# A change to a kernel

A Trainium2 kernel in raw Bass. Each change is traced through the code before it is run; then its result is given, and at the end why.

## The inputs

From the reference program:

~~~python
kernel_name = 'mk_adj_preln_d1_adj_256_a09931'
_drawn_inputs = setup_inputs
def setup_inputs(seed: int = 0):
    np.random.seed(seed)
    _w = jnp.asarray
    def _rec_inputs():
        import jax
        import jax.numpy as jnp
        _gk = jax.random.key(seed)
        x = -0.0006008 + 1.001 * jax.random.normal(jax.random.fold_in(_gk, 1), (8192, 256), jnp.float32)
        _a = jax.random.bernoulli(jax.random.fold_in(_gk, 2), 0.000488281, (8192, 8192))
        adj = _a.astype(jnp.int32)
        return x, adj
    x, adj = _rec_inputs()
    def _L0_gnn_setup():
        import jax, jax.numpy as jnp
        import numpy as np
        N, D_IN, D_OUT = (10000, 256, 256)
        key = jax.random.key(seed)
        k1, k2, k3, k4 = jax.random.split(key, 4)
        def xavier(k, shape, gain=1.414):
            fan_in, fan_out = (shape[0], shape[1])
            bound = gain * np.sqrt(6.0 / (fan_in + fan_out))
            return jax.random.uniform(k, shape, jnp.float32, -bound, bound)
        return {'input': jax.random.normal(k1, (N, D_IN), jnp.float32), 'adj': jax.random.randint(k2, (N, N), 0, 2, jnp.int32), 'M': N, 'W': xavier(k3, (D_IN, D_OUT)), 'b': jnp.zeros((D_OUT,), jnp.float32), 'a': xavier(k4, (D_OUT, 1))}
    _L0_gnn_all = _L0_gnn_setup()
    _L0_gnn_in = {k: v for k, v in _L0_gnn_all.items() if k in ('W', 'b', 'a', )}
    del _L0_gnn_all
    return {
        "x": x,
        "adj": adj,
        "L0_gnn_W": _L0_gnn_in["W"],
        "L0_gnn_b": _L0_gnn_in["b"],
        "L0_gnn_a": _L0_gnn_in["a"],
    }
def setup_inputs(seed=0):
    import zlib
    import numpy as np
    out = dict(_drawn_inputs(seed))
    spreads = {'L0_gnn_b': (0.0, 0.547)}
    factors = {}
    for name, (base, spread) in spreads.items():
        noise = np.random.default_rng([zlib.crc32(name.encode()), seed]).standard_normal(out[name].shape)
        drawn = base * np.exp(spread * noise) if base else spread * noise
        out[name] = jnp.asarray(drawn.astype(out[name].dtype))
    for name, factor in factors.items():
        out[name] = (out[name] * factor).astype(out[name].dtype)
    return out
~~~

## The kernel

This version passes the check below. Parts that the changes do not touch are left out, as marked.

~~~python
import concourse.bass as bass
from concourse import mybir
from contextlib import ExitStack
def gnn_layer(nc: bass.Bass, x: bass.AP, adj: bass.AP, W: bass.AP, b: bass.AP, a: bass.AP, out: bass.AP):
    f32, bf16, i32, u32 = mybir.dt.float32, mybir.dt.bfloat16, mybir.dt.int32, mybir.dt.uint32
    ALU, ACT, AX = mybir.AluOpType, mybir.ActivationFunctionType, mybir.AxisListType
    P = 128
    N, D = x.shape
    T = N // P
    DK = D // P
    HALF = N // 2
    NBLK = 8
    BW = N // NBLK
    BANK = 512
    NB = BW // BANK
    NCH = 4
# ... lines 17 to 23 stand in the diff
    NBATCH = T // BATCH
    QUAD = 4
    LAG = 2 * NBATCH
    GB = 8
    EXPMASK, MANT, EBIAS = 0x7F800000, 23, 127
    table = nc.dram_tensor("table", (N, TW), f32, kind="Internal").ap()
    erow = nc.dram_tensor("erow", (T, P), f32, kind="Internal").ap()
    x_b = x.rearrange("(n i p) d -> n p i d", p=P, i=BATCH)
# ... lines 32 to 36 left out
    with ExitStack() as ctx:
        def sb(name, shape, dt):
            return ctx.enter_context(nc.sbuf_tensor(name, shape, dt))
        def ps(name, shape, dt=f32):
            return ctx.enter_context(nc.psum_tensor(name, shape, dt))
        def sem(name):
            return ctx.enter_context(nc.semaphore(name))
        ident = sb("ident", [P, P], f32)
        shifts = sb("shifts", [P, NBLK, P], bf16)
        ones = sb("ones", [P, P], f32)
        base = sb("base", [P, NCH, 8], f32)
        w_sb = sb("w_sb", [P, DK, D], f32)
        bias = sb("bias", [P, D], f32)
# ... lines 50 to 53 left out
        deg = sb("deg", [P, T], f32)
        found = sb("found", [P, T], f32)
        vals = sb("vals", [P, 2, NF], f32)
        pos = sb("pos", [P, NF], u32)
        expo = sb("expo", [P, 2, NF], i32)
        col = sb("col", [P, NF], f32)
        key = sb("key", [P, 2, NF], f32)
# ... lines 61 to 80 stand in the diff
        var = sb("var", [P, BATCH], f32)
        std = sb("std", [P, BATCH], f32)
        rstd = sb("rstd", [P, BATCH], f32)
        nmr = sb("nmr", [P, BATCH], f32)
        h = sb("h", [P, 2, D], f32)
        hT = sb("hT", [P, 2, D], f32)
        zb = sb("zb", [P, 2, D], f32)
        th = sb("th", [P, 2, D], f32)
        junk = sb("junk", [P, D], f32)
        stage = sb("stage", [P, 2, QUAD, TW], f32)
        hsum = sb("hsum", [P, 2, QUAD], f32)
# ... lines 92 to 98 stand in the diff
        tlist = sb("tlist", [1, T], f32)
        tiles = sb("tiles", [1, T], i32)
        nflag = sb("nflag", [1, 1], f32)
# ... lines 102 to 110 stand in the diff
        x_in = [sem(f"x_in{p}") for p in range(2)]
        var_ready = sem("var_ready")
# ... lines 113 to 116 left out
        hT_ready = [sem(f"hT_ready{p}") for p in range(2)]
        z_psum = [sem(f"z_psum{p}") for p in range(2)]
        z_staged = [sem(f"z_staged{p}") for p in range(2)]
# ... lines 120 to 124 left out
        stage_free = [sem(f"stage_free{p}") for p in range(2)]
        adj_in = [[sem(f"adj_in{p}{i}") for i in range(2)] for p in range(2)]
# ... lines 127 to 139 stand in the diff
        lost_ready = sem("lost_ready")
        lost_psum = sem("lost_psum")
        list_ready = sem("list_ready")
        et_psum = sem("et_psum")
# ... lines 144 to 148 left out
        g_table = [sem(f"g_table{p}") for p in range(2)]
        g_nmax = sem("g_nmax")
        g_w = sem("g_w")
# ... lines 152 to 156 left out
        g_out = sem("g_out")
        g_stored = sem("g_stored")
# ... lines 159 to 187 stand in the diff
            return (k, 0) if par == 1 else (k - 1, 1)
        @block.sync
        def _(sp):
            sp.dma_start(w_sb[:, :, :], W.rearrange("(k p) d -> p k d", p=P)).then_inc(params_in, 16)
            sp.dma_start(bias[:, :], b.partition_broadcast(P)).then_inc(params_in, 16)
            sp.dma_start(avec[:, :], a.rearrange("d o -> (o d)").partition_broadcast(P)).then_inc(params_in, 16)
            with sp.Fori(0, T // 2) as k:
                for par in range(2):
                    for i in range(2):
                        sp.wait_ge(adj_free[par][i], free(k))
# ... lines 198 to 202 left out
            with sp.If(count > 0):
                for par in range(2):
                    sp.wait_ge(ot_out[par], 16 * (T // 2))
# ... lines 206 to 208 left out
                sp.sem_inc(g_stored, 1)
                with sp.Fori(0, count) as r:
                    tile = sp.value_load(tiles[0:1, bass.ds(r, 1)], min_val=0, max_val=T - 1)
                    sp.wait_ge(g_stored, free(r))
# ... lines 213 to 219 stand in the diff
                    sp.wait_ge(g_ot, r + 1)
                    sp.dma_start(out[bass.ds(tile * P, P), :], ot[:, 0, :]).then_inc(g_out, 16)
                    sp.wait_ge(g_out, 16 * (r + 1))
                    sp.sem_inc(g_stored, 1)
        @block.gpsimd
        def _(pool):
            for q in range(2):
# ... lines 227 to 243 stand in the diff
                                        channel_multiplier=1).then_inc(consts, 1)
            for n in range(NBATCH):
                for q in range(BATCH // QUAD):
                    g = n * (BATCH // QUAD) + q
                    pool.wait_ge(staged, g + 1)
                    pool.dma_start(table_q[g], stage[:, g % 2, :, :]).then_inc(stored, 16)
                    pool.wait_ge(stored, 16 * (g + 1))
                    pool.sem_inc(stage_free[g % 2], 1)
# ... lines 252 to 271 stand in the diff
        @block.scalar
        def _(act):
# ... lines 274 to 281 stand in the diff
                                         accum_out=halfdeg[:, i, bass.ds(2 * k + par, 1)])\
                      .then_inc(adj_free[par][i], 1)
            def relu(d, bp, hf, j):
# ... lines 285 to 291 stand in the diff
                m, u, q = 4 * (4 * d + 2 * bp + hf) + j // 2, j % 2, j // 4
# ... lines 293 to 299 stand in the diff
                act.wait_ge(dotted[u], free(m))
                nc.scalar.activation(th[:, u, :], zb[:, u, :], ACT.Tanh,
                                     accum_out=hsum[:, q, j % 4:j % 4 + 1]).then_inc(th_ready[u], 1)
            for u in range(2):
                act.sem_inc(h_ready[u], 1)
                act.sem_inc(z_staged[u], 1)
                act.sem_inc(th_ready[u], 1)
            with act.Fori(0, NBATCH // 2) as d:
                for bp in range(2):
# ... lines 309 to 311 left out
                    with act.Fori(0, 2) as hf:
                        relu(d, bp, hf, 0)
                        relu(d, bp, hf, 1)
                        for j in range(8):
                            stage_z(d, bp, hf, j)
                            if j + 2 < 8:
                                relu(d, bp, hf, j + 2)
# ... lines 319 to 346 stand in the diff
            count = act.value_load(ntiles[0:1, 0:1], min_val=0, max_val=T)
# ... lines 348 to 367 stand in the diff
                    for j in range(NBLK // 2):
                        for n in range(NB):
                            last = nc.tensor.matmul(packed[par][n][:, :], shifts[:, i * NBLK // 2 + j, :],
                                                    mask[:, par, i, j * BW + n * BANK:j * BW + (n + 1) * BANK],
                                                    start=(i == 0 and j == 0), stop=(i == 1 and j == NBLK // 2 - 1))
                    last.then_inc(mask_free[par][i], 1)
            def turn(d, bp, hf, j):
                m, u = 4 * (4 * d + 2 * bp + hf) + j // 2, j % 2
                pe.wait_ge(h_ready[u], ready(m))
                pe.wait_ge(hT_ready[u], free(m))
                for c in range(DK):
                    last = nc.tensor.transpose(pT[u][:, c * P:(c + 1) * P], h[:, u, c * P:(c + 1) * P], ident[:, :])
                last.then_inc(hT_psum[u], 1)
            def project(d, bp, hf, j):
                m, u = 4 * (4 * d + 2 * bp + hf) + j // 2, j % 2
# ... lines 383 to 389 stand in the diff
                for bp in range(2):
                    with pe.Fori(0, 2) as hf:
# ... lines 392 to 396 left out
                    pack(2 * d + bp, 0)
# ... lines 398 to 417 stand in the diff
                nc.tensor.transpose(pz[0][0:T, 0:P], escores[:, :], ident[:, :]).then_inc(et_psum, 1)
                with pe.Fori(0, count) as r:
# ... lines 420 to 428 stand in the diff
                        return last
                    pe.wait_ge(g_w, r + 1)
                    for q in range(NQ):
                        if q >= 2:
                            pe.wait_ge(g_wT[q % 2], NQ // 2 * r + q // 2)
                        for c in range(4):
                            last = nc.tensor.transpose(packed[q % 2][0][:, c * P:(c + 1) * P],
                                                       g_w_f[:, (4 * q + c) * P:(4 * q + c + 1) * P], ident[:, :])
                        last.then_inc(g_tr[q % 2], 1)
# ... lines 438 to 441 left out
        def _(dve):
            for par in range(2):
                dve.sem_inc(packed_free[par], 1)
# ... lines 445 to 455 stand in the diff
                chunks = [packed[par][c * CW // BANK][:, c * CW % BANK:c * CW % BANK + CW] for c in range(NCH)]
                for c in range(NCH):
                    v.max(out=vals[:, 0, 8 * c:8 * c + 8], in_=chunks[c])
                v.drain()
                for c in range(NCH):
                    last = v.max_index(out=pos[:, 8 * c:8 * c + 8], in_max=vals[:, 0, 8 * c:8 * c + 8],
                                       in_values=chunks[c])
                last.then_inc(packed_free[par], 1)
                v.tensor_single_scalar(expo[:, 0, :], vals[:, 0, :].bitcast(i32), EXPMASK, op=ALU.bitwise_and)
                v.drain()
                v.tensor_tensor(vals[:, 1, :], vals[:, 0, :], expo[:, 0, :].bitcast(f32), op=ALU.subtract)
                v.tensor_tensor(col[:, :], base[:, :, :].rearrange("p c e -> p (c e)"), pos[:, :], op=ALU.subtract)
                v.drain()
                v.tensor_single_scalar(expo[:, :, :], vals[:, :, :].bitcast(i32), MANT, op=ALU.logical_shift_right)
                v.drain()
                for o in range(2):
                    v.scalar_tensor_tensor(key[:, o, :], in0=expo[:, o, :], scalar=-float(BW), in1=col[:, :],
                                           op0=ALU.mult, op1=ALU.add)
                v.drain()
                v.scalar_tensor_tensor(key2[:, :], in0=vals[:, :, :].rearrange("p o f -> p (o f)"), scalar=0.0,
                                       in1=key[:, :, :].rearrange("p o f -> p (o f)"), op0=ALU.is_gt, op1=ALU.mult)
                v.drain()
                v.max(out=top[:, 0:8], in_=key2[:, :])
                v.drain()
                v.match_replace(out=key2[:, :], in_to_replace=top[:, 0:8], in_values=key2[:, :], imm_value=0.0)
                v.drain()
                v.max(out=top[:, 8:16], in_=key2[:, :])
# ... lines 483 to 496 stand in the diff
                dve.wait_ge(th_ready[u], free(m))
                nc.vector.tensor_tensor(zb[:, u, :], stage[:, q, j % 4, 0:D], bias[:, :],
                                        op=ALU.add).then_inc(zb_ready[u], 1)
            def dot_a(d, bp, hf, j):
                m, u, q = 4 * (4 * d + 2 * bp + hf) + j // 2, j % 2, j // 4
                dve.wait_ge(th_ready[u], ready(m))
                nc.vector.scalar_tensor_tensor(junk[:, :], in0=th[:, u, :], scalar=1.0, in1=avec[:, :],
                                               op0=ALU.mult, op1=ALU.mult,
                                               accum_out=escore[:, q, j % 4:j % 4 + 1]).then_inc(dotted[u], 1)
            def scores(d, bp, hf, q):
                nc.vector.drain()
                nc.vector.tensor_scalar(epen[:, q, :], hsum[:, q, :], 0.0, NEG, op0=ALU.is_equal, op1=ALU.mult)
# ... lines 509 to 515 stand in the diff
                    v = nc.vector
# ... lines 517 to 523 stand in the diff
                    v.tensor_tensor(var[:, :], stats[:, :, 2], stats[:, :, 5], op=ALU.add)
                    v.drain()
                    v.scalar_tensor_tensor(mdif[:, :], in0=mdif[:, :], scalar=0.25, in1=mdif[:, :],
                                           op0=ALU.mult, op1=ALU.mult)
                    v.tensor_scalar(var[:, :], var[:, :], 1.0 / D, EPS, op0=ALU.mult, op1=ALU.add)
                    v.drain()
                    v.tensor_tensor(var[:, :], var[:, :], mdif[:, :], op=ALU.add).then_inc(var_ready, 1)
                    dve.wait_ge(std_ready, 2 * d + bp + 1)
                    v.reciprocal(rstd[:, :], std[:, :])
                    v.drain()
                    v.scalar_tensor_tensor(nmr[:, :], in0=msum[:, :], scalar=-0.5, in1=rstd[:, :],
                                           op0=ALU.mult, op1=ALU.mult).then_inc(rstd_ready, 1)
                    with dve.Fori(0, 2) as hf:
                        copy_hT(d, bp, hf, 0)
                        copy_hT(d, bp, hf, 1)
                        for j in range(8):
# ... lines 540 to 543 left out
                            if j % 4 == 3:
# ... lines 545 to 603 stand in the diff
            v.drain()
            for g in range(T // 8):
                v.max(out=tlist[:, 8 * g:8 * g + 8], in_=tkey[:, :])
                v.drain()
                v.match_replace(out=tkey[:, :], in_to_replace=tlist[:, 8 * g:8 * g + 8], in_values=tkey[:, :],
                                imm_value=0.0)
                v.drain()
            v.tensor_scalar(tiles[:, :], tlist[:, :], -1.0, float(T), op0=ALU.mult, op1=ALU.add)
            v.drain().then_inc(list_ready, 1)
            dve.wait_ge(list_ready, 1)
            count = dve.value_load(ntiles[0:1, 0:1], min_val=0, max_val=T)
            with dve.If(count > 0):
                dve.wait_ge(et_psum, 1)
                v.tensor_copy(eT[:, :], pz[0][0:T, 0:P]).then_inc(et_ready, 1)
                with dve.Fori(0, count) as r:
                    dve.wait_ge(g_adj, 16 * (r + 1))
                    v.tensor_scalar(g_mask_f, g_mask_i, 0.0, NEG, op0=ALU.is_le, op1=ALU.mult)
                    v.drain()
# ... lines 622 to 635 stand in the diff
                            dve.wait_ge(g_mm[q % 2], NQ // 2 * r + q // 2)
# ... lines 637 to 643 stand in the diff
    import numpy as _np
# ... lines 645 to 656 left out
~~~

## The check

Each version is built for the chip and then run in the instruction-level simulator with its race detector on. The run must end, and the outputs must be finite and agree with the reference within bounds. A version can fail by a data race, a semaphore race, a deadlock, NaN or inf, wrong values, a read of memory that it has not written, or a refusal by the build. The simulator fills memory that was never written with NaN and refuses most reads of bytes that still belong to an earlier tile.

## Change 1, to the kernel above

~~~diff
--- before.py
+++ after.py
@@ -17,7 +17,11 @@
     CW = BW // NCH
     NF = NCH * 8
     K = 16
-    TW = D + 1
+    NG = 5
+    CAP = NG * P
+    LW = K + 2
+    TW = D + 2
+    ONE, E = D, D + 1
     NEG = -1e30
     EPS = 1e-5
     BATCH = 16
@@ -61,20 +65,35 @@
         key2 = sb("key2", [P, 2 * NF], f32)
         top = sb("top", [P, K], f32)
         junk16 = sb("junk16", [P, K], f32)
-        keys = sb("keys", [P, T, K], f32)
-        slots = sb("slots", [P, 2, K, TW], f32)
-        idx = sb("idx", [P, 2, K], u32)
-        pen = sb("pen", [P, 2, K], f32)
-        sc = sb("sc", [P, 2, K], f32)
-        rmax = sb("rmax", [P, 2, 1], f32)
-        nmax = sb("nmax", [P, 2, 1], f32)
-        wt = sb("wt", [P, 2, K], f32)
-        den = sb("den", [P, 2, 1], f32)
-        dmax = sb("dmax", [P, 2, 1], f32)
-        rden = sb("rden", [P, 2, 1], f32)
-        diag = sb("diag", [P, 2, K, P], f32)
+        lists = sb("lists", [P, T, LW], f32)
+        upto = sb("upto", [P, P], f32)
+        place = sb("place", [P, CAP], f32)
+        nth = sb("nth", [P, NG, K], f32)
+        number = sb("number", [P, NG, P], f32)
+        ends = sb("ends", [P, 1], f32)
+        begun = sb("begun", [P, CAP], f32)
+        band = sb("band", [P, 2, CAP], f32)
+        which = sb("which", [P, 2, NG, K], f32)
+        edge = sb("edge", [P, NG, K], f32)
+        ekey = sb("ekey", [P, NG], f32)
+        idx = sb("idx", [P, 2, NG], u32)
+        owner = sb("owner", [P, 2, NG], f32)
+        slots = sb("slots", [P, 2, NG, TW], f32)
+        back = sb("back", [P, 2, NG, P], f32)
+        pen = sb("pen", [P, K], f32)
+        which_e = sb("which_e", [P, 2, NG, K], f32)
+        sc = sb("sc", [P, K], f32)
+        rmax = sb("rmax", [P, 1], f32)
+        nmax = sb("nmax", [P, 1], f32)
+        arg = sb("arg", [P, NG], f32)
+        wt = sb("wt", [P, 2, NG], f32)
+        wback = sb("wback", [P, 2, NG, P], f32)
+        dmax = sb("dmax", [P, 1], f32)
+        rden = sb("rden", [P, 1], f32)
         xt = sb("xt", [P, 2, D], f32)
         ot = sb("ot", [P, 2, D], f32)
+        xb = sb("xb", [P, 2, BATCH * D], f32)
+        xrows = xb[:, :, :].rearrange("p b (i d) -> p b i d", d=D)
         stats = sb("stats", [P, BATCH, 6], f32)
         msum = sb("msum", [P, BATCH], f32)
         mdif = sb("mdif", [P, BATCH], f32)
@@ -92,7 +111,9 @@
         escore = sb("escore", [P, 2, QUAD], f32)
         epen = sb("epen", [P, 2, QUAD], f32)
         escores = sb("escores", [P, T], f32)
-        lost = sb("lost", [P, T], f32)
+        lost = sb("lost", [P, 2, T], f32)
+        tover = sb("tover", [1, T], f32)
+        den = sb("den", [P, 1], f32)
         tord = sb("tord", [1, T], f32)
         tflag = sb("tflag", [1, T], f32)
         tkey = sb("tkey", [1, T], f32)
@@ -102,9 +123,13 @@
         ntiles = sb("ntiles", [1, 1], i32)
         eT = sb("eT", [T, P], f32)
         packed = [[ps(f"packed{p}{n}", [P, BANK]) for n in range(NB)] for p in range(2)]
-        pT = [ps(f"pT{p}", [P, D]) for p in range(2)]
-        pz = [ps(f"pz{p}", [P, D]) for p in range(2)]
+        pT = [ps(f"pT{p}", [P, BANK]) for p in range(2)]
+        pz = [ps(f"pz{p}", [P, BANK]) for p in range(2)]
         acc = pT
+        found_at = pz[0][:, 0:NG * LW].rearrange("p (g w) -> p g w", w=LW)
+        es = pz[1][:, 0:K]
+        end = pz[1][:, K:K + 1]
+        nmax_at = pz[1][:, 2 * K:2 * K + NG]
         consts = sem("consts")
         gconst = sem("gconst")
         params_in = sem("params_in")
@@ -127,13 +152,22 @@
         adj_free = [[sem(f"adj_free{p}{i}") for i in range(2)] for p in range(2)]
         mask_free = [[sem(f"mask_free{p}{i}") for i in range(2)] for p in range(2)]
         packed_free = [sem(f"packed_free{p}") for p in range(2)]
-        idx_ready = [sem(f"idx_ready{p}") for p in range(2)]
-        gathering = [sem(f"gathering{p}") for p in range(2)]
+        idx_ready = sem("idx_ready")
+        gathering = sem("gathering")
         gathered = [sem(f"gathered{p}") for p in range(2)]
-        sc_ready = [sem(f"sc_ready{p}") for p in range(2)]
-        wt_ready = [sem(f"wt_ready{p}") for p in range(2)]
-        diag_ready = [sem(f"diag_ready{p}") for p in range(2)]
-        acc_ready = [sem(f"acc_ready{p}") for p in range(2)]
+        back_ready = sem("back_ready")
+        which_e_ready = sem("which_e_ready")
+        es_ready = sem("es_ready")
+        nmax_ready = sem("nmax_ready")
+        nmax_at_ready = sem("nmax_at_ready")
+        arg_ready = sem("arg_ready")
+        wt_ready = sem("wt_ready")
+        wback_ready = sem("wback_ready")
+        acc_ready = sem("acc_ready")
+        band_ready = sem("band_ready")
+        found_at_ready = sem("found_at_ready")
+        end_ready = sem("end_ready")
+        end_used = sem("end_used")
         xt_in = [sem(f"xt_in{p}") for p in range(2)]
         ot_ready = [sem(f"ot_ready{p}") for p in range(2)]
         ot_out = [sem(f"ot_out{p}") for p in range(2)]
@@ -159,29 +193,37 @@
         g_mask_i = adj_sb[:, 0, :, :].rearrange("p h c -> p (h c)")
         g_mask_f = g_mask_i.bitcast(f32)
         g_w_f = adj_sb[:, 1, :, :].rearrange("p h c -> p (h c)").bitcast(f32)
-        g_tab = [slots[:, p, 0:GB, :] for p in range(2)]
-        g_wTs = [diag[:, p, 0:4, :].rearrange("p k c -> p (k c)") for p in range(2)]
-        NG = T // GB
+        g_tab = [xb[:, p, 0:GB * TW].rearrange("p (i c) -> p i c", c=TW) for p in range(2)]
+        g_wTs = [wback[:, p, 0:4, :].rearrange("p k c -> p (k c)") for p in range(2)]
+        NL = T // GB
         NQ = T // 4
-        NCONST = 5 + NBLK
+        NCONST = 12 + NBLK
         block = ctx.enter_context(nc.Block())
-        def steps(engine, step):
-            step(0, 0, first=True)
-            step(0, 1)
-            step(1, 0)
-            step(1, 1)
-            with engine.Fori(2, (T - LAG) // 2) as k:
+        def steps(engine, step, scans):
+            full = scans // 2
+            for k in range(2):
+                for par in range(2):
+                    step(k, par, first=(k + par == 0))
+            with engine.Fori(2, full) as k:
                 step(k, 0)
                 step(k, 1)
-            with engine.Fori((T - LAG) // 2, T // 2 - 1) as k:
-                step(k, 0, scan_too=False)
-                step(k, 1, scan_too=False)
-            step(T // 2 - 1, 0, scan_too=False)
-            step(T // 2 - 1, 1, scan_too=False, last=True)
+            if scans % 2:
+                step(full, 0)
+                step(full, 1, scanning=False)
+                full += 1
+            with engine.Fori(full, T // 2 - 1) as k:
+                step(k, 0, scanning=False)
+                step(k, 1, scanning=False)
+            step(T // 2 - 1, 0, scanning=False, ahead=1)
+            step(T // 2 - 1, 1, scanning=False, ahead=0)
         def free(m):
             return m + 1
         def ready(m):
             return m + 2
+        def free2(n):
+            return n + 1
+        def ready2(n):
+            return n + 3
         def after(k, par):
             return (k, 1) if par == 0 else (k + 1, 0)
         def before(k, par):
@@ -213,7 +255,7 @@
                     sp.dma_start(g_mask_i, adj[bass.ds(tile * P, P), :]).then_inc(g_adj, 16)
                     sp.dma_start(g_w_f, erow.rearrange("t p -> (t p)").partition_broadcast(P)).then_inc(g_e, 16)
                     sp.dma_start(xt[:, 0, :], x[bass.ds(tile * P, P), :]).then_inc(g_x, 16)
-                    for g in range(NG):
+                    for g in range(NL):
                         if g >= 2:
                             sp.wait_ge(g_mm[1], NQ // 2 * r + g - 1)
                         sp.dma_start(g_tab[g % 2], table_g[g]).then_inc(g_table[g % 2], 16)
@@ -227,17 +269,28 @@
                 pool.sem_inc(stage_free[q], 1)
             nc.gpsimd.memset(ident[:, :], 0.0).then_inc(gconst, 1)
             nc.gpsimd.memset(shifts[:, :, :], 0.0).then_inc(gconst, 1)
-            nc.gpsimd.memset(slots[:, :, :, D:TW], 0.0).then_inc(consts, 1)
             for par in range(2):
-                pool.dma_start(slots[:, par, :, 0:D], x_b[par]).then_inc(x_in[par], 16)
-            nc.gpsimd.memset(ones[:, :], 1.0).then_inc(consts, 1)
+                pool.dma_start(xrows[:, par, :, :], x_b[par]).then_inc(x_in[par], 16)
+            nc.gpsimd.memset(ones[:, :], 1.0).then_inc(gconst, 1)
+            nc.gpsimd.memset(stage[:, :, :, ONE], 1.0).then_inc(consts, 1)
+            nc.gpsimd.memset(slots[:, :, :, :], 0.0).then_inc(consts, 1)
+            nc.gpsimd.iota(lists[:, :, K + 1], pattern=[[0, T]], base=1, channel_multiplier=1,
+                           allow_small_or_imprecise_dtypes=True).then_inc(consts, 1)
+            nc.gpsimd.iota(place[:, :], pattern=[[1, CAP]], base=0, channel_multiplier=0,
+                           allow_small_or_imprecise_dtypes=True).then_inc(consts, 1)
+            nc.gpsimd.iota(nth[:, :, :], pattern=[[P, NG], [-1, K]], base=0, channel_multiplier=1,
+                           allow_small_or_imprecise_dtypes=True).then_inc(consts, 1)
+            nc.gpsimd.iota(number[:, :, :], pattern=[[0, NG], [1, P]], base=1, channel_multiplier=0,
+                           allow_small_or_imprecise_dtypes=True).then_inc(consts, 1)
             nc.gpsimd.iota(base[:, :, :], pattern=[[-CW, NCH], [0, 8]], base=N + EBIAS * BW,
                            channel_multiplier=0, allow_small_or_imprecise_dtypes=True).then_inc(consts, 1)
             nc.gpsimd.iota(tord[:, :], pattern=[[-1, T]], base=T, channel_multiplier=0,
                            allow_small_or_imprecise_dtypes=True).then_inc(consts, 1)
-            pool.wait_ge(gconst, 2)
+            pool.wait_ge(gconst, 3)
             nc.gpsimd.affine_select(out=ident[:, :], in_=ident[:, :], compare_op=ALU.not_equal, fill=1.0,
                                     base=0, pattern=[[-1, P]], channel_multiplier=1).then_inc(consts, 1)
+            nc.gpsimd.affine_select(out=upto[:, :], in_=ones[:, :], compare_op=ALU.is_ge, fill=0.0,
+                                    base=0, pattern=[[1, P]], channel_multiplier=-1).then_inc(consts, 1)
             for j in range(NBLK):
                 nc.gpsimd.affine_select(out=shifts[:, j, :], in_=shifts[:, j, :], compare_op=ALU.not_equal,
                                         fill=float(2 ** j), base=0, pattern=[[-1, P]],
@@ -252,20 +305,22 @@
                 if n + 2 < NBATCH:
                     for u in range(2):
                         pool.wait_ge(h_ready[u], ready(BATCH // 2 * (n + 1) - 1))
-                    pool.dma_start(slots[:, n % 2, :, 0:D], x_b[n + 2]).then_inc(x_in[n % 2], 16)
+                    pool.dma_start(xrows[:, n % 2, :, :], x_b[n + 2]).then_inc(x_in[n % 2], 16)
             last_row = pool.alloc_register("last_row")
             pool.reg_mov(last_row, N - 1)
             def gather(k, par):
-                pool.wait_ge(idx_ready[par], k + 1)
-                pool.wait_ge(acc_ready[par], free(k))
-                pool.sem_inc(gathering[par], 1)
-                def fetch(s):
+                n = 2 * k + par
+                pool.wait_ge(idx_ready, n + 1)
+                pool.wait_ge(acc_ready, free2(n))
+                pool.sem_inc(gathering, 1)
+                for g in range(NG):
                     pool.indirect_dma_start(
-                        out=slots[:, par, s, :], out_offset=None, in_=table[:, :],
-                        in_offset=bass.IndirectOffsetOnAxis(ap=idx[:, par, s:s + 1], axis=0),
+                        out=slots[:, par, g, :], out_offset=None, in_=table[:, :],
+                        in_offset=bass.IndirectOffsetOnAxis(ap=idx[:, par, g:g + 1], axis=0),
                         bounds_check=last_row, oob_is_err=False).then_inc(gathered[par], 16)
-                for s in range(K):
-                    fetch(s)
+                nc.gpsimd.tensor_tensor(back[:, par, :, :], number[:, :, :],
+                                        owner[:, par, :].unsqueeze(2).broadcast_to([P, NG, P]),
+                                        op=ALU.is_equal).then_inc(back_ready, 1)
             with pool.Fori(0, T // 2) as k:
                 gather(k, 0)
                 gather(k, 1)
@@ -274,8 +329,8 @@
             for par in range(2):
                 for i in range(2):
                     act.sem_inc(adj_free[par][i], 1)
-            def scan(k, par):
-                for i in range(2):
+            def scan(k, par, halves=(0, 1)):
+                for i in halves:
                     act.wait_ge(adj_in[par][i], 16 * (k + 1))
                     act.wait_ge(mask_free[par][i], free(k))
                     nc.scalar.activation(mask[:, par, i, :], adj_sb[:, par, i, :], ACT.Relu,
@@ -285,7 +340,7 @@
                 m, u = 4 * (4 * d + 2 * bp + hf) + j // 2, j % 2
                 act.wait_ge(hT_psum[u], free(m))
                 i = 8 * hf + j
-                nc.scalar.activation(h[:, u, :], slots[:, bp, bass.ds(i, 1), 0:D].rearrange("p o d -> p (o d)"),
+                nc.scalar.activation(h[:, u, :], xrows[:, bp, bass.ds(i, 1), :].rearrange("p o d -> p (o d)"),
                                      ACT.Relu, scale=rstd[:, bass.ds(i, 1)],
                                      bias=nmr[:, bass.ds(i, 1)]).then_inc(h_ready[u], 1)
             def stage_z(d, bp, hf, j):
@@ -293,7 +348,7 @@
                 act.wait_ge(z_psum[u], ready(m))
                 if j % 4 == 0:
                     act.wait_ge(stage_free[q], free(4 * d + 2 * bp + hf))
-                nc.scalar.copy(stage[:, q, j % 4, 0:D], pz[u][:, :]).then_inc(z_staged[u], 1)
+                nc.scalar.copy(stage[:, q, j % 4, 0:D], pz[u][:, 0:D]).then_inc(z_staged[u], 1)
             def tanh(d, bp, hf, j):
                 m, u, q = 4 * (4 * d + 2 * bp + hf) + j // 2, j % 2, j // 4
                 act.wait_ge(zb_ready[u], ready(m))
@@ -319,28 +374,28 @@
                             tanh(d, bp, hf, j)
                     scan(2 * d + bp, 0)
                     scan(2 * d + bp, 1)
-            def exps(k, par):
-                act.wait_ge(sc_ready[par], k + 1)
-                nc.scalar.activation(wt[:, par, :], sc[:, par, :], ACT.Exp, bias=nmax[:, par, :],
-                                     accum_out=den[:, par, :]).then_inc(wt_ready[par], 1)
             def load_x(k, par):
-                act.wait_ge(ot_ready[par], free(k))
+                act.wait_ge(ot_ready, free2(2 * k + par))
                 act.dma_start(xt[:, par, :], x_t[bass.ds(2 * k + par, 1), :, :].rearrange("o p d -> (o p) d"))\
                    .then_inc(xt_in[par], 16)
             def store(k, par):
-                act.wait_ge(ot_ready[par], ready(k))
+                act.wait_ge(ot_ready, ready2(2 * k + par))
                 act.dma_start(out_t[bass.ds(2 * k + par, 1), :, :].rearrange("o p d -> (o p) d"), ot[:, par, :])\
                    .then_inc(ot_out[par], 16)
-            def step(k, par, first=False, scan_too=True, last=False):
-                load_x(k, par)
-                if scan_too:
-                    scan(k + LAG // 2, par)
-                exps(k, par)
+            def step(k, par, first=False, scanning=True, ahead=2):
+                if scanning:
+                    scan(k + LAG // 2 + 1, par, [0])
+                act.wait_ge(arg_ready, 2 * k + par + 1)
+                nc.scalar.activation(wt[:, par, :], arg[:, :], ACT.Exp).then_inc(wt_ready, 1)
+                if scanning:
+                    scan(k + LAG // 2 + 1, par, [1])
                 if not first:
                     store(*before(k, par))
-                if last:
-                    store(k, par)
-            steps(act, step)
+                load_x(k, par)
+            scan(LAG // 2, 0)
+            scan(LAG // 2, 1)
+            steps(act, step, T - LAG - 2)
+            store(T // 2 - 1, 1)
             for par in range(2):
                 act.wait_ge(ot_out[par], 16 * (T // 2))
             act.wait_ge(list_ready, 1)
@@ -348,20 +403,20 @@
             with act.If(count > 0):
                 with act.Fori(0, count) as r:
                     act.wait_ge(g_nmax, r + 1)
-                    nc.scalar.activation(g_w_f, g_w_f, ACT.Exp, bias=nmax[:, 0, :],
-                                         accum_out=den[:, 0, :]).then_inc(g_w, 1)
+                    nc.scalar.activation(g_w_f, g_w_f, ACT.Exp, bias=nmax[:, :],
+                                         accum_out=den[:, :]).then_inc(g_w, 1)
         @block.tensor
         def _(pe):
             for par in range(2):
                 pe.sem_inc(hT_psum[par], 1)
                 pe.sem_inc(z_psum[par], 1)
-                pe.sem_inc(acc_ready[par], 1)
+                pe.sem_inc(acc_ready, 1)
                 for i in range(2):
                     pe.sem_inc(mask_free[par][i], 1)
             pe.wait_ge(consts, NCONST)
             pe.wait_ge(params_in, 48)
-            def pack(k, par):
-                for i in range(2):
+            def pack(k, par, halves=(0, 1)):
+                for i in halves:
                     pe.wait_ge(adj_free[par][i], ready(k))
                     if i == 0:
                         pe.wait_ge(packed_free[par], free(k))
@@ -383,7 +438,7 @@
                 pe.wait_ge(hT_ready[u], ready(m))
                 pe.wait_ge(z_staged[u], free(m))
                 for c in range(DK):
-                    last = nc.tensor.matmul(pz[u][:, :], hT[:, u, c * P:(c + 1) * P], w_sb[:, c, :],
+                    last = nc.tensor.matmul(pz[u][:, 0:D], hT[:, u, c * P:(c + 1) * P], w_sb[:, c, :],
                                             start=(c == 0), stop=(c == DK - 1))
                 last.then_inc(z_psum[u], 1)
             with pe.Fori(0, NBATCH // 2) as d:
@@ -398,20 +453,59 @@
                     pack(2 * d + bp, 1)
             for u in range(2):
                 pe.wait_ge(z_staged[u], ready(T // 2 - 1))
-            def sum_slots(k, par):
-                pe.wait_ge(diag_ready[par], k + 1)
-                pe.wait_ge(ot_ready[par], free(k))
-                for s in range(K):
-                    last = nc.tensor.matmul(acc[par][:, :], diag[:, par, s, :], slots[:, par, s, 0:D],
-                                            start=(s == 0), stop=(s == K - 1))
-                last.then_inc(acc_ready[par], 1)
-            def step(k, par, first=False, scan_too=True, last=False):
-                if scan_too:
-                    pack(k + LAG // 2, par)
-                sum_slots(k, par)
-            steps(pe, step)
+            def prefix(k, par):
+                n = 2 * k + par
+                nc.tensor.matmul(end, upto[:, :], found[:, bass.ds(n, 1)], start=True, stop=True).then_inc(end_ready, 1)
+            def look_up(k, par):
+                n = 2 * k + par
+                pe.wait_ge(band_ready, n + 1)
+                for g in range(NG):
+                    last = nc.tensor.matmul(found_at[:, g, :], band[:, par, g * P:(g + 1) * P],
+                                            lists[:, bass.ds(n, 1), :].rearrange("p o w -> p (o w)"),
+                                            start=True, stop=True)
+                last.then_inc(found_at_ready, 1)
+            def scores_back(k, par):
+                n = 2 * k + par
+                pe.wait_ge(back_ready, n + 1)
+                pe.wait_ge(which_e_ready, n + 1)
+                for g in range(NG):
+                    last = nc.tensor.matmul(es, back[:, par, g, :], which_e[:, par, g, :],
+                                            start=(g == 0), stop=(g == NG - 1))
+                last.then_inc(es_ready, 1)
+            def max_out(k, par):
+                pe.wait_ge(nmax_ready, 2 * k + par + 1)
+                for g in range(NG):
+                    last = nc.tensor.matmul(nmax_at[:, g:g + 1], band[:, par, g * P:(g + 1) * P], nmax[:, :],
+                                            start=True, stop=True)
+                last.then_inc(nmax_at_ready, 1)
+            def sum_edges(k, par):
+                n = 2 * k + par
+                pe.wait_ge(wback_ready, n + 1)
+                pe.wait_ge(ot_ready, free2(n))
+                for g in range(NG):
+                    last = nc.tensor.matmul(acc[par][:, 0:D + 1], wback[:, par, g, :], slots[:, par, g, 0:D + 1],
+                                            start=(g == 0), stop=(g == NG - 1))
+                last.then_inc(acc_ready, 1)
+            def step(k, par, first=False, scanning=True, ahead=2):
+                scores_back(k, par)
+                if ahead == 2:
+                    prefix(k + 1, par)
+                if scanning:
+                    pack(*after(k + LAG // 2, par), [0])
+                max_out(k, par)
+                if scanning:
+                    pack(*after(k + LAG // 2, par), [1])
+                sum_edges(k, par)
+                if ahead == 2:
+                    look_up(k + 1, par)
+            pack(LAG // 2, 0)
+            for par in range(2):
+                prefix(0, par)
+                look_up(0, par)
+            steps(pe, step, T - LAG - 1)
             pe.wait_ge(lost_ready, 1)
-            nc.tensor.matmul(pT[0][:, 0:T], ones[:, :], lost[:, :], start=True, stop=True).then_inc(lost_psum, 1)
+            nc.tensor.matmul(pT[0][:, 0:2 * T], ones[:, :], lost[:, :, :].rearrange("p a t -> p (a t)"),
+                             start=True, stop=True).then_inc(lost_psum, 1)
             pe.wait_ge(list_ready, 1)
             count = pe.value_load(ntiles[0:1, 0:1], min_val=0, max_val=T)
             with pe.If(count > 0):
@@ -420,9 +514,9 @@
                     def products(q):
                         pe.wait_ge(g_wT[q % 2], NQ // 2 * r + q // 2 + 1)
                         g = q // 2
-                        pe.wait_ge(g_table[g % 2], 16 * (NG // 2 * r + g // 2 + 1))
+                        pe.wait_ge(g_table[g % 2], 16 * (NL // 2 * r + g // 2 + 1))
                         for c in range(4):
-                            last = nc.tensor.matmul(acc[0][:, :], g_wTs[q % 2][:, c * P:(c + 1) * P],
+                            last = nc.tensor.matmul(acc[0][:, 0:D], g_wTs[q % 2][:, c * P:(c + 1) * P],
                                                     g_tab[g % 2][:, 4 * (q % 2) + c, 0:D],
                                                     start=(q == 0 and c == 0), stop=(q == NQ - 1 and c == 3))
                         last.then_inc(g_mm[q % 2], 1)
@@ -445,11 +539,11 @@
                 dve.sem_inc(hT_ready[par], 1)
                 dve.sem_inc(zb_ready[par], 1)
                 dve.sem_inc(dotted[par], 1)
-                dve.sem_inc(ot_ready[par], 1)
+                dve.sem_inc(ot_ready, 1)
             dve.wait_ge(consts, NCONST)
             dve.wait_ge(params_in, 48)
+            v = nc.vector
             def scan(k, par):
-                v = nc.vector
                 dve.wait_ge(mask_free[par][1], ready(k))
                 v.tensor_tensor(deg[:, bass.ds(2 * k + par, 1)], halfdeg[:, 0, bass.ds(2 * k + par, 1)],
                                 halfdeg[:, 1, bass.ds(2 * k + par, 1)], op=ALU.add)
@@ -483,14 +577,14 @@
                 v.drain()
                 v.tensor_scalar(junk16[:, :], top[:, :], 0.0, None, op0=ALU.is_gt, op1=ALU.add,
                                 accum_out=found[:, bass.ds(2 * k + par, 1)])
-                v.tensor_scalar(keys[:, bass.ds(2 * k + par, 1), :].rearrange("p o s -> p (o s)"), top[:, :],
+                v.tensor_scalar(lists[:, bass.ds(2 * k + par, 1), 0:K].rearrange("p o s -> p (o s)"), top[:, :],
                                 1.0, None, op0=ALU.mult)
                 v.drain()
             def copy_hT(d, bp, hf, j):
                 m, u = 4 * (4 * d + 2 * bp + hf) + j // 2, j % 2
                 dve.wait_ge(hT_psum[u], ready(m))
                 dve.wait_ge(z_psum[u], free(m))
-                nc.vector.tensor_copy(hT[:, u, :], pT[u][:, :]).then_inc(hT_ready[u], 1)
+                nc.vector.tensor_copy(hT[:, u, :], pT[u][:, 0:D]).then_inc(hT_ready[u], 1)
             def add_bias(d, bp, hf, j):
                 m, u, q = 4 * (4 * d + 2 * bp + hf) + j // 2, j % 2, j // 4
                 dve.wait_ge(z_staged[u], ready(m))
@@ -509,7 +603,7 @@
                 nc.vector.drain()
                 g = 2 * (4 * d + 2 * bp + hf) + q
                 nc.vector.tensor_tensor(escores[:, bass.ds(QUAD * g, QUAD)], escore[:, q, :], epen[:, q, :], op=ALU.add)
-                nc.vector.tensor_tensor(stage[:, q, :, D], escore[:, q, :], epen[:, q, :],
+                nc.vector.tensor_tensor(stage[:, q, :, E], escore[:, q, :], epen[:, q, :],
                                         op=ALU.add).then_inc(staged, 1)
             with dve.Fori(0, NBATCH // 2) as d:
                 for bp in range(2):
@@ -517,7 +611,7 @@
                     with dve.Fori(0, BATCH) as i:
                         dve.wait_ge(x_in[bp], 16 * (d + 1))
                         v.bn_stats(out=stats[:, bass.ds(i, 1), :].rearrange("p o s -> p (o s)"),
-                                   in_=slots[:, bp, bass.ds(i, 1), 0:D].rearrange("p o d -> p (o d)"))
+                                   in_=xrows[:, bp, bass.ds(i, 1), :].rearrange("p o d -> p (o d)"))
                     v.drain()
                     v.tensor_tensor(msum[:, :], stats[:, :, 1], stats[:, :, 4], op=ALU.add)
                     v.tensor_tensor(mdif[:, :], stats[:, :, 1], stats[:, :, 4], op=ALU.subtract)
@@ -545,59 +639,101 @@
                                 scores(d, bp, hf, j // 4)
                     scan(2 * d + bp, 0)
                     scan(2 * d + bp, 1)
-            def issue(k, par):
-                n = 2 * k + par
-                nc.vector.tensor_scalar(idx[:, par, :], keys[:, bass.ds(n, 1), :].rearrange("p o s -> p (o s)"),
-                                        -1.0, float(N), op0=ALU.mult, op1=ALU.add).then_inc(idx_ready[par], 1)
-                nc.vector.tensor_scalar(pen[:, par, :], keys[:, bass.ds(n, 1), :].rearrange("p o s -> p (o s)"),
-                                        0.0, NEG, op0=ALU.is_equal, op1=ALU.mult)
-            def score(k, par):
-                v = nc.vector
-                dve.wait_ge(gathered[par], 16 * K * (k + 1))
-                v.tensor_tensor(sc[:, par, :], slots[:, par, :, D], pen[:, par, :], op=ALU.add)
-                v.drain()
-                v.tensor_reduce(rmax[:, par, :], sc[:, par, :], axis=AX.X, op=ALU.max)
-                v.drain()
-                v.tensor_scalar(nmax[:, par, :], rmax[:, par, :], -1.0, -NEG / 10, op0=ALU.mult, op1=ALU.min)\
-                 .then_inc(sc_ready[par], 1)
-            def spread(k, par):
-                v = nc.vector
-                dve.wait_ge(wt_ready[par], k + 1)
-                v.tensor_tensor(diag[:, par, :, :], ident[:, :].unsqueeze(1).broadcast_to([P, K, P]),
-                                wt[:, par, :].unsqueeze(2).broadcast_to([P, K, P]), op=ALU.mult)\
-                 .then_inc(diag_ready[par], 1)
-                v.tensor_scalar(dmax[:, par, :], den[:, par, :], 1e-30, None, op0=ALU.max)
-                v.drain()
-                v.reciprocal(rden[:, par, :], dmax[:, par, :])
-                v.drain()
+            v = nc.vector
+            def select(k, par):
+                dve.wait_ge(found_at_ready, 2 * k + par + 1)
+                v.tensor_tensor(which[:, par, :, :], nth[:, :, :],
+                                found_at[:, :, K:K + 1].broadcast_to([P, NG, K]), op=ALU.is_equal)
+                v.tensor_copy(owner[:, par, :], found_at[:, :, K + 1])
+                v.drain()
+                v.tensor_tensor(edge[:, :, :], which[:, par, :, :], found_at[:, :, 0:K], op=ALU.mult)
+                v.drain()
+                v.tensor_reduce(ekey[:, :], edge[:, :, :], axis=AX.X, op=ALU.add)
+                v.drain()
+                v.tensor_scalar(idx[:, par, :], ekey[:, :], -1.0, float(N), op0=ALU.mult, op1=ALU.add)\
+                 .then_inc(idx_ready, 1)
+            def score_edges(k, par):
+                n = 2 * k + par
+                dve.wait_ge(gathered[par], 16 * NG * (k + 1))
+                v.tensor_tensor(which_e[:, par, :, :], which[:, par, :, :],
+                                slots[:, par, :, E:E + 1].broadcast_to([P, NG, K]), op=ALU.mult)\
+                 .then_inc(which_e_ready, 1)
+                v.tensor_scalar(pen[:, :], lists[:, bass.ds(n, 1), 0:K].rearrange("p o s -> p (o s)"),
+                                0.0, NEG, op0=ALU.is_equal, op1=ALU.mult)
+            def bounds(k, par):
+                n = 2 * k + par
+                dve.wait_ge(end_ready, n + 1)
+                v.tensor_tensor(lists[:, bass.ds(n, 1), K], end, found[:, bass.ds(n, 1)], op=ALU.subtract)
+                v.tensor_copy(ends[:, :], end)
+            def row_max(k, par):
+                dve.wait_ge(es_ready, 2 * k + par + 1)
+                v.tensor_tensor(sc[:, :], es, pen[:, :], op=ALU.add)
+                v.drain()
+                v.tensor_reduce(rmax[:, :], sc[:, :], axis=AX.X, op=ALU.max)
+                v.drain()
+                v.tensor_scalar(nmax[:, :], rmax[:, :], -1.0, -NEG / 10, op0=ALU.mult, op1=ALU.min)\
+                 .then_inc(nmax_ready, 1)
+            def less_max(k, par):
+                dve.wait_ge(nmax_at_ready, 2 * k + par + 1)
+                v.tensor_tensor(arg[:, :], slots[:, par, :, E], nmax_at, op=ALU.add)
+                v.drain()
+                v.tensor_scalar(arg[:, :], arg[:, :], 1.0, None, op0=ALU.min).then_inc(arg_ready, 1)
+            def lay_out(k, par):
+                n = 2 * k + par
+                v.drain()
+                v.tensor_scalar(begun[:, :], place[:, :], lists[:, bass.ds(n, 1), K], None, op0=ALU.is_ge)
+                v.drain()
+                v.scalar_tensor_tensor(band[:, par, :], in0=place[:, :], scalar=ends[:, :], in1=begun[:, :],
+                                       op0=ALU.is_lt, op1=ALU.mult).then_inc(band_ready, 1)
+            def weigh(k, par):
+                dve.wait_ge(wt_ready, 2 * k + par + 1)
+                v.tensor_tensor(wback[:, par, :, :], back[:, par, :, :],
+                                wt[:, par, :].unsqueeze(2).broadcast_to([P, NG, P]), op=ALU.mult)\
+                 .then_inc(wback_ready, 1)
             def finish(k, par):
-                dve.wait_ge(acc_ready[par], ready(k))
+                n = 2 * k + par
+                dve.wait_ge(acc_ready, ready2(n))
+                v.tensor_scalar(dmax[:, :], acc[par][:, D:D + 1], 1e-30, None, op0=ALU.max)
+                v.drain()
+                v.reciprocal(rden[:, :], dmax[:, :])
+                v.drain()
                 dve.wait_ge(xt_in[par], 16 * (k + 1))
                 if not (isinstance(k, int) and k == 0):
                     dve.wait_ge(ot_out[par], 16 * k)
-                nc.vector.scalar_tensor_tensor(ot[:, par, :], in0=acc[par][:, :], scalar=rden[:, par, :],
-                                               in1=xt[:, par, :], op0=ALU.mult, op1=ALU.add)\
-                  .then_inc(ot_ready[par], 1)
-            def step(k, par, first=False, scan_too=True, last=False):
-                if first:
-                    issue(k, par)
-                if not last:
-                    issue(*after(k, par))
-                if scan_too:
+                v.scalar_tensor_tensor(ot[:, par, :], in0=acc[par][:, 0:D], scalar=rden[:, :],
+                                       in1=xt[:, par, :], op0=ALU.mult, op1=ALU.add).then_inc(ot_ready, 1)
+            def step(k, par, first=False, scanning=True, ahead=2):
+                if ahead >= 1:
+                    select(*after(k, par))
+                score_edges(k, par)
+                if scanning:
                     scan(k + LAG // 2, par)
-                score(k, par)
+                if ahead == 2:
+                    bounds(k + 1, par)
+                row_max(k, par)
                 if not first:
                     finish(*before(k, par))
-                spread(k, par)
-                if last:
-                    finish(k, par)
-            steps(dve, step)
-            v = nc.vector
+                less_max(k, par)
+                if ahead == 2:
+                    lay_out(k + 1, par)
+                weigh(k, par)
+            for par in range(2):
+                bounds(0, par)
+                lay_out(0, par)
+                if par == 0:
+                    select(0, 0)
+            steps(dve, step, T - LAG)
+            finish(T // 2 - 1, 1)
             v.drain()
-            v.tensor_tensor(lost[:, :], deg[:, :], found[:, :], op=ALU.subtract).then_inc(lost_ready, 1)
+            v.tensor_copy(lost[:, 1, :], found[:, :])
+            v.tensor_tensor(lost[:, 0, :], deg[:, :], found[:, :], op=ALU.subtract).then_inc(lost_ready, 1)
             dve.wait_ge(lost_psum, 1)
-            v.tensor_scalar(tflag[:, :], pT[0][0:1, 0:T], 0.0, None, op0=ALU.is_gt, op1=ALU.add,
-                            accum_out=nflag[:, :])
+            v.tensor_scalar(tover[:, :], pT[0][0:1, T:2 * T], float(CAP), None, op0=ALU.is_gt)
+            v.drain()
+            v.scalar_tensor_tensor(tflag[:, :], in0=pT[0][0:1, 0:T], scalar=0.0, in1=tover[:, :],
+                                   op0=ALU.is_gt, op1=ALU.max)
+            v.drain()
+            v.tensor_reduce(nflag[:, :], tflag[:, :], axis=AX.X, op=ALU.add)
             v.drain()
             v.tensor_tensor(tkey[:, :], tflag[:, :], tord[:, :], op=ALU.mult)
             v.tensor_copy(ntiles[:, :], nflag[:, :])
@@ -622,14 +758,14 @@
                     dve.wait_ge(g_e, 16 * (r + 1))
                     v.tensor_tensor(g_w_f, g_w_f, g_mask_f, op=ALU.add)
                     v.drain()
-                    v.tensor_reduce(rmax[:, 0, :], g_w_f, axis=AX.X, op=ALU.max)
+                    v.tensor_reduce(rmax[:, :], g_w_f, axis=AX.X, op=ALU.max)
                     v.drain()
-                    v.tensor_scalar(nmax[:, 0, :], rmax[:, 0, :], -1.0, -NEG / 10, op0=ALU.mult, op1=ALU.min)\
+                    v.tensor_scalar(nmax[:, :], rmax[:, :], -1.0, -NEG / 10, op0=ALU.mult, op1=ALU.min)\
                      .then_inc(g_nmax, 1)
                     dve.wait_ge(g_w, r + 1)
-                    v.tensor_scalar(dmax[:, 0, :], den[:, 0, :], 1e-30, None, op0=ALU.max)
+                    v.tensor_scalar(dmax[:, :], den[:, :], 1e-30, None, op0=ALU.max)
                     v.drain()
-                    v.reciprocal(rden[:, 0, :], dmax[:, 0, :])
+                    v.reciprocal(rden[:, :], dmax[:, :])
                     for q in range(NQ):
                         dve.wait_ge(g_tr[q % 2], NQ // 2 * r + q // 2 + 1)
                         if q >= 2:
@@ -637,7 +773,7 @@
                         v.tensor_copy(g_wTs[q % 2], packed[q % 2][0][:, :]).then_inc(g_wT[q % 2], 1)
                     dve.wait_ge(g_mm[1], NQ // 2 * (r + 1))
                     dve.wait_ge(g_x, 16 * (r + 1))
-                    v.scalar_tensor_tensor(ot[:, 0, :], in0=acc[0][:, :], scalar=rden[:, 0, :], in1=xt[:, 0, :],
+                    v.scalar_tensor_tensor(ot[:, 0, :], in0=acc[0][:, 0:D], scalar=rden[:, :], in1=xt[:, 0, :],
                                            op0=ALU.mult, op1=ALU.add).then_inc(g_ot, 1)
 _INS = ['x', 'adj', 'L0_gnn_W', 'L0_gnn_b', 'L0_gnn_a']
 def kernel(**inputs):
~~~

### Trace

1. The diff, in order.
   - Constants: `NG = 5`, `CAP = 640`, `LW = 18`, `TW = D + 2 = 258`, `ONE = 256`, `E = 257`.
   - SBUF: per-slot buffers `keys`, `diag` and the 16-slot `slots` go; `lists`, `upto`, `place`, `nth`, `number`, `band`, `which`, `back`, `wback`, `xb` and others come. `lost` and `tover` change the fallback flags.
   - PSUM: `pT`, `pz` become full banks. `found_at` lies in `pz[0]`; `es`, `end`, `nmax_at` lie in `pz[1]`.
   - Semaphores: many per-parity ones become single counters, with `free2`/`ready2`.
   - `NCONST` goes from `5 + NBLK` to `12 + NBLK`; `steps` takes a scan count.
   - Pool: new memsets, iotas and an `affine_select`; the gather fetches 5 groups and builds `back`.
   - ACT, PE, DVE: new step bodies; fallback operands are renamed.

2. Scan schedule. T = 64, NBATCH = 4, LAG = 8. Do the three engines still cover tiles 8..63? ACT scans 8 and 9 first, then step n scans n+10 for 54 steps, 10..63. PE packs 8, then n+9 for 55 steps, 9..63; the odd branch gives `step(27, 0)`, whose `after(31, 0)` is (31,1), tile 63. DVE scans n+8 for 56 steps, 8..63. All three end at tile 63.

3. Bank `pz[1]`. Can PE write `end` while DVE reads `es`? In a step with `ahead == 2`, PE issues `scores_back(n)` and then `prefix(n+2)`. DVE runs `bounds(k + 1, par)`, which waits `end_ready` for n+3, before `row_max` reads `es`. PE's `max_out` waits `nmax_ready`, incremented after drains that follow the reads. The next `scores_back` waits `which_e_ready`, which follows the drain in `less_max`. The `es` group issues its five matmuls with nothing between, so no other `start=True` clears its bits midway. The Trainium skill's PSUM page asks for guarding by bank and quadrant; these waits do that.

4. Bank `pz[0]`. `look_up(n+2)` waits `band_ready` n+3, which `lay_out` raises in DVE step n after `select(n+1)` has read `found_at` and drained. In the prologue, `band_ready` 2 comes after `select(0, 0)`. These accesses are ordered.

5. Buffer reuse by Pool. `gather(n)` waits `acc_ready >= n+1`; with two initial increments that means `sum_edges` through n-2 is complete, so `slots[par]` and `back[par]` are free. `owner[par]` and `idx[par]` are rewritten by `select(n+2)` in step n+1, after DVE has seen `gathered[par]` and `es_ready` of n, the latter implying `back_ready`. `ot_ready` is incremented only by DVE and `acc_ready` only by PE, so each count has a single meaning. `load_x(n)` waits n+1, meaning `finish(n-2)` is done, which is right for two `xt` halves.

6. Values. Place c owned by row p satisfies begin <= c < end; `nth` is c - s, so equality with begin picks s = c - begin. An unowned place gets key 0 and idx N, outside `last_row`; its slot keeps old finite data, or the memset zeros at first, and its `back` row is zero since `number` starts at 1. The argument is capped at 1 before Exp, so it stays finite. A tile has about 512 edges on average, below 640, and a larger total sets `tover`.

7. Space. `adj_sb` 65536 and `mask` 32768 bytes follow from their indexing. The large new set (`lists` 4608, `upto` 512, `place` 2560, `nth` 320, `number` 2560, `begun` 2560, `band` 5120, `which` 640, `edge` 320, `slots` 10320, `back` 5120, `which_e` 640, `wback` 5120, `xb` 32768) is 73168. `w_sb`, `bias`, `avec`, `ident`, `ones`, `shifts` add 7168; `h`, `hT`, `zb`, `th`, `junk`, `stage`, `xt`, `ot` add 21568. That makes 200208, and the small tensors add roughly 6.6 KB, about 206.9 KB. The Trainium skill's SBUF page gives about 208 KiB usable, 212992 bytes. It fits, with the declarations in the omitted lines inferred. PSUM is 4 + 2 + 2 = 8 banks.

8. The constants barrier. Do the increments of `consts` reach the new `NCONST`? First the old code. It increments `consts` at the `slots` memset, the `ones` memset, the `base` iota, the `tord` iota and the `ident` `affine_select`, 5, then once for each of 8 `shifts` selects: 13. Its `NCONST = 5 + NBLK` is 13, an exact match, so no omitted line is needed to supply any.
   The new code:
   - `memset(stage[:, :, :, ONE], 1.0)`: 1
   - `memset(slots[:, :, :, :], 0.0)`: 2
   - iota `lists`: 3
   - iota `place`: 4
   - iota `nth`: 5
   - iota `number`: 6
   - iota `base`: 7
   - iota `tord`: 8
   - `affine_select` `ident`: 9
   - `affine_select` `upto`: 10
   - eight `shifts` selects: 18

   `ones` now increments `gconst`, as `wait_ge(gconst, 3)` expects; that wait is met by `ident`, `shifts` and `ones`. The two `x_b` loads increment `x_in`.

9. Could the missing two come from elsewhere? `NCONST = 12 + NBLK` is 20. The Pool hunk is contiguous from the `stage_free` increments to the `shifts` selects, so nothing is hidden in it. No added line on SP, ACT, PE or DVE increments `consts`. Lines left out are unchanged, and the old exact count leaves them no share. The semaphore stops at 18.

10. Who waits? PE has `pe.wait_ge(consts, NCONST)` before its first pack, and DVE has `dve.wait_ge(consts, NCONST)` before `bn_stats`. Both need 20 and stay blocked. ACT can mask adjacency until `mask_free` is exhausted and then stops, because PE never packs. SP stops at `adj_free`. Pool blocks at `pool.wait_ge(staged, g + 1)` with g = 0, since DVE never raises `staged`. No engine can free another.

11. Weighing. The PSUM sharing, counters and scan split hold as traced. The barrier shortfall of 2 is independent of schedule and is met before any projection or output. The run is expected to stall with PE and DVE waiting on `consts` at 18 of 20, so a hang is the forecast.

Verdict before the run: it deadlocks (chance of passing: 3 in 100).

### Result

The version was refused by the build.

~~~text
AssertionError: tensor_tensor on nc.gpsimd: is_equal with in0 dt.float32, in1 dt.float32 and out dt.float32 has no Pool-engine datapath: with a floating-point out the Pool engine runs only pow, or add, subtract and mult on floating-point inputs (neuron-cc: NCC_IBIR766 "the Pool engine only supports pow/add/subtract/mult for float TensorTensor", or NCC_IXCG966 / NCC_IXCG083 when in0 is a 32- or 64-bit integer); use nc.vector.tensor_tensor
  line 791, in kernel: gnn_layer(nc, *args, out)
  line 266, in gnn_layer: @block.gpsimd
  line 325, in _: gather(k, 0)
  line 321, in gather: nc.gpsimd.tensor_tensor(back[:, par, :, :], number[:, :, :],
~~~

## Trying a fix

The message refuses a Pool `tensor_tensor` with `is_equal` on float32 operands: Pool has no such datapath. The added write of `back` in `gather` sets it off. The refusal hides more faults. `ot_ready` is still a list of two semaphores, while the changed engine code waits on it and increments it as one counter. `consts` stops at 18 against `NCONST` of 20, as steps 8 and 9 found. The repair here builds `back` on DVE, with one `back_ready` increment per tile. `select` fits: `owner` is drained there, and `row_max` of tile n-2 has waited `es_ready`, so PE has finished with that half of `back`. After the scans end, `pen` also passes from `score_edges` to `row_max` without a drain, and `es_ready` follows only `which_e`; a drain mends that.

~~~diff
--- before.py
+++ after.py
@@ -170,5 +170,5 @@
         end_used = sem("end_used")
         xt_in = [sem(f"xt_in{p}") for p in range(2)]
-        ot_ready = [sem(f"ot_ready{p}") for p in range(2)]
+        ot_ready = sem("ot_ready")
         ot_out = [sem(f"ot_out{p}") for p in range(2)]
         lost_ready = sem("lost_ready")
@@ -198,5 +198,5 @@
         NL = T // GB
         NQ = T // 4
-        NCONST = 12 + NBLK
+        NCONST = 10 + NBLK
         block = ctx.enter_context(nc.Block())
         def steps(engine, step, scans):
@@ -319,7 +319,4 @@
                         in_offset=bass.IndirectOffsetOnAxis(ap=idx[:, par, g:g + 1], axis=0),
                         bounds_check=last_row, oob_is_err=False).then_inc(gathered[par], 16)
-                nc.gpsimd.tensor_tensor(back[:, par, :, :], number[:, :, :],
-                                        owner[:, par, :].unsqueeze(2).broadcast_to([P, NG, P]),
-                                        op=ALU.is_equal).then_inc(back_ready, 1)
             with pool.Fori(0, T // 2) as k:
                 gather(k, 0)
@@ -653,4 +650,7 @@
                 v.tensor_scalar(idx[:, par, :], ekey[:, :], -1.0, float(N), op0=ALU.mult, op1=ALU.add)\
                  .then_inc(idx_ready, 1)
+                v.tensor_tensor(back[:, par, :, :], number[:, :, :],
+                                owner[:, par, :].unsqueeze(2).broadcast_to([P, NG, P]),
+                                op=ALU.is_equal).then_inc(back_ready, 1)
             def score_edges(k, par):
                 n = 2 * k + par
@@ -668,4 +668,5 @@
             def row_max(k, par):
                 dve.wait_ge(es_ready, 2 * k + par + 1)
+                v.drain()
                 v.tensor_tensor(sc[:, :], es, pen[:, :], op=ALU.add)
                 v.drain()
~~~

DVE accepts the comparison, and `select` runs once for each of the 64 tiles, so the `back_ready` count holds. `ot_ready` starts at 2 and gains 1 per `finish`, which is what `free2` and `ready2` assume. `consts` meets 18 of 18, and the drain covers `pen`. No space is added. The remaining risk is a fault in the PE or DVE code that the early refusal hid, such as an operand form or a race in the shared banks; the recounted waits favour a pass. Chance of passing: 64 in 100.

The patched version passed the check.

The run confirms the patch as a whole: the build accepts it and the check passes, but it was not run on a chip. The comparison is the same, so this cures the fault. It gives up the part of the change that put `back` on Pool beside the gathers; DVE takes it on. No run tested the `ot_ready`, `NCONST` or drain hunk alone. The drain could also stand at the end of `score_edges`.

## Why change 1 failed

The rule that decides the case comes from the message: with a floating-point output, a Pool `tensor_tensor` runs pow, or add, subtract and mult on floating-point inputs, and no comparison. Before the change, the printed Pool code had no `tensor_tensor` at all; `diag` was built on DVE in `spread`.

The engine blocks are traced in the order written, so the scalar, tensor and vector blocks were not reached. A semaphore used as one counter must be declared as one, and a wait must not ask for more than its increments supply.

On a chip. The build refuses this version, so no program exists and nothing reaches a chip.

The trace in hindsight. No step tested the new Pool compare. Step 1 mentions it only as "builds `back`", and step 6 uses its values, taking it as granted that the engine can run it. The op, the f32 declarations and the engine are all printed.

Step 5 is false where it says "`ot_ready` is incremented only by DVE", as a single counter: the failing version still declares a list, yet calls `dve.sem_inc(ot_ready, 1)`. The patched version declares one semaphore.

Steps 8 and 9 count correctly, and the patched version passes with `10 + NBLK` = 18. Step 10 is false where it says that ACT can mask adjacency until `mask_free` is exhausted: in the batch loop `stage_z` comes before the first `scan`, and its `act.wait_ge(z_psum[u], ready(m))` needs a projection that the blocked PE never makes. ACT would stop before masking anything. The hang was not run, because the build stopped earlier.

Step 11 is false where it says that the counters hold as traced, for the same `ot_ready`, and where it expects the version to run and stall.

No step followed `pen`, which lies in SBUF. Where no `scan` stands between, no drain separates its write from its read. The patched version adds `v.drain()` in `row_max`; the version without it was not run.

To carry over. When a change adds a compute instruction on Pool, check its op against its form (`tensor_tensor` or `tensor_scalar`) and dtypes before tracing semaphores, since a build refusal comes before any hang. When per-parity semaphores are merged into one counter, read each declaration as well as each use.
